# A change to a kernel

A Trainium2 kernel in raw Bass. Each change is traced through the code before it is run; then its result is given, and at the end why.

## The inputs

From the reference program:

~~~python
kernel_name = 'mk_flamingo_gated_d1_seqx_r4_4ac406'
~~~

The reference program's inputs, by name, type and shape:

~~~text
x: float32 [128, 128, 256]
ctx_1024: float32 [128, 128, 256]
fside_Bx16xSxS2_0: float32 [128, 16, 128, 128]
g_xattn: float32 [1]
g_ffn: float32 [1]
L0_xattn_Wq: float32 [256, 256]
L0_xattn_bq: float32 [256]
L0_xattn_Aq: float32 [8, 256]
L0_xattn_Bq: float32 [256, 8]
L0_xattn_Wk: float32 [256, 256]
L0_xattn_bk: float32 [256]
L0_xattn_Ak: float32 [8, 256]
L0_xattn_Bk: float32 [256, 8]
L0_xattn_Wv: float32 [256, 256]
L0_xattn_bv: float32 [256]
L0_xattn_Av: float32 [8, 256]
L0_xattn_Bv: float32 [256, 8]
L0_ffn_Wg: float32 [256, 8]
L0_ffn_bg: float32 [8]
L0_ffn_W1: float32 [8, 256, 256]
L0_ffn_b1: float32 [8, 256]
L0_ffn_W2: float32 [8, 256, 256]
L0_ffn_b2: float32 [8, 256]
~~~

## The kernel

This version passes the check below. Parts that the changes do not touch are left out, as marked.

~~~python
from contextlib import ExitStack
import concourse.bass as bass
from concourse import mybir
F32 = mybir.dt.float32
I32 = mybir.dt.int32
BF16 = mybir.dt.bfloat16
ALU = mybir.AluOpType
ACT = mybir.ActivationFunctionType
AX = mybir.AxisListType
P = 128
N = 128
HID = 256
KC = HID // P
HEADS = 16
D = HID // HEADS
RANK = 8
LORA = 16.0 / RANK
EXPERTS = 8
EPS = 1e-5
TOKENS = N * P
U = 8
FT = 256
HALVES = FT // P
TILES = 72
FU = 8
NO_TOKEN = 1 << 20
STRIDE = TOKENS + FT
DUMMY = EXPERTS * STRIDE
ROW = 272
KINDS = 2 * EXPERTS
CELL = 32
STRIP = 32
STRIPS = P // STRIP
C_ID, C_TRI, C_ONE, C_IOTA, C_BASE = 0, 128, 256, 384, 416
C_HALF = 448
C_ODD, C_EVEN = 449, 450
C_END = 451
R_M = 0
R_J = R_M + EXPERTS * (TOKENS // FT)
R_J256 = R_J + TILES * KINDS
R_A = R_J256 + TILES
R_E = R_A + KINDS
R_END = R_E + EXPERTS
class At:
    def __init__(self, i, k, width):
        self.i, self.k, self.width = i, k, width
    def slot(self, m):
        return self.k % m
    def n(self, mul=1, add=0):
        v = self.k * mul + add
        return self.i * (self.width * mul) + v
    def per(self, m, mul=1, add=0):
        v = (self.k // m) * mul + add
        return self.i * (self.width // m * mul) + v
    def minus(self, lag):
        return At(self.i, self.k - lag, self.width)
    def reached(self, least):
        return not isinstance(self.i, int) or self.i * self.width + self.k >= least
def run_steps(eng, first, last, width, loop_rounds, body, heads=None):
    a, b = loop_rounds
    for s in range(first, a * width):
        body(0, s)
    with eng.bass.Fori(a, b, engines=bass.OrderedEngineSet([eng.engine]), head_slot=heads) as i:
        for k in range(width):
            body(i, k)
    for s in range(b * width, last + 1):
        body(0, s)
def flamingo_block(nc, x, ctx_in, bias, g_xattn, g_ffn, wqT, bq, aq, bqT, wkT, bk, ak, bkT, wvT, bv, av, bvT,
                   wg, bg, w1, w2, b2, consts, row_consts, ids_const, out):
    ctx = ExitStack()
    with ctx:
        def sb(name, shape, dt=F32):
            return ctx.enter_context(nc.sbuf_tensor(name, shape, dt))
        def sem(name):
            return ctx.enter_context(nc.semaphore(name))
        rows_dram = nc.dram_tensor("rows_dram", (DUMMY + FT, ROW), F32, kind="Internal").ap()
        b2_dram = nc.dram_tensor("b2_dram", (EXPERTS, 3, HID), BF16, kind="Internal").ap()
        cst = sb("cst", [P, C_END])
        row = sb("row", [1, R_END])
        ids8 = sb("ids8", [P, 8])
        vacant = sb("vacant", [P, 2 * ROW])
        ident, tri, ones = cst[:, C_ID:C_ID + P], cst[:, C_TRI:C_TRI + P], cst[:, C_ONE:C_ONE + P]
        minus_half = cst[:, C_HALF:C_HALF + 1]
        half_rows = [cst[:, C_EVEN:C_EVEN + 1], cst[:, C_ODD:C_ODD + 1]]
        iota = cst[:, C_IOTA:C_IOTA + 32].rearrange("p (j e) -> p j e", e=EXPERTS)
        ebase = cst[:, C_BASE:C_BASE + 32].rearrange("p (j e) -> p j e", e=EXPERTS)
        W = {w: sb(f"w{w}", [P, KC, HID]) for w in "qkv"}
        A = {w: sb(f"a{w}", [RANK, HID]) for w in "qkv"}
        B = {w: sb(f"b{w}", [RANK, HID]) for w in "qkv"}
        bq_col = sb("bq_col", [P, KC])
        bk_col = sb("bk_col", [P, KC])
        bk_half = sb("bk_half", [P, 2, KC])
        bv_row, bv_rest = sb("bv_row", [1, HID]), sb("bv_rest", [1, HID])
# ... lines 94 to 96 left out
        bg_all = sb("bg_all", [P, EXPERTS])
        wg_sb = sb("wg_sb", [P, KC, EXPERTS])
# ... lines 99 to 104 left out
        XT = sb("XT", [P, 2, 2 * KC, 2 * P])
        QT = sb("QT", [P, 2, KC, 2 * P])
        KT = sb("KT", [P, 2, KC, 2, 2, P])
        V = sb("V", [P, 8, HEADS, CELL])
        PT = sb("PT", [P, 2, HEADS * P])
        OT = sb("OT", [P, HEADS // 4 * P])
        negmax = sb("negmax", [P, 2, HEADS])
        rden = sb("rden", [P, HEADS])
        x2n = sb("x2n", [P, 8, ROW])
        xn2, x2id = x2n[:, :, 0:HID], x2n[:, :, HID]
        ln = x2n[:, :, HID + 1:HID + 9].rearrange("p t (n c) -> p t n c", c=4)
        x2 = sb("x2", [P, 2, HID])
        x2T = sb("x2T", [P, 2, KC, P])
        st, mv = sb("st", [P, 2, 6]), sb("mv", [P, 2, 2])
        ve = sb("ve", [P, 2])
        L = sb("L", [P, 4, EXPERTS])
        lmax, key, pick = sb("lmax", [P, 4]), sb("key", [P, 4, EXPERTS]), sb("pick", [P, 4])
        OH = sb("OH", [P, 4, EXPERTS])
        CNT = sb("CNT", [P, 5, EXPERTS])
        where = sb("where", [P, 4, EXPERTS])
        slot_f = sb("slot_f", [P, 4])
        slot_i = sb("slot_i", [P, 2, 4], I32)
# ... lines 127 to 147 left out
        b2_parts = sb("b2_parts", [EXPERTS, 3, HID], BF16)
        og = sb("og", [P, 2, HALVES, HID])
        x2g = sb("x2g", [P, 2, HALVES, HID])
        inv = sb("inv", [P, 8, HALVES])
        bank = [ctx.enter_context(nc.psum_tensor(f"bank{i}", [P, 512], F32)) for i in range(8)]
        b_s, b_t = bank[0:4], bank[4:6]
        b_x, b_o = bank[6], bank[7]
        b_v, b_x2 = b_s[2], b_s[3]
        o_ps = b_o[:].rearrange("p (h c) -> p h c", c=CELL)
        log_ps = o_ps[:, 0, D + 4:D + 4 + EXPERTS]
        pos_ps = o_ps[:, 1:HEADS:4, D + 4:D + 4 + EXPERTS]
        s_set, s_warm, s_ones = sem("s_set"), sem("s_warm"), sem("s_ones")
        s_bv, bv_in, s_b2, b2_out = sem("s_bv"), sem("bv_in"), sem("s_b2"), sem("b2_out")
        vacant_ok, vacant_out, tail_out = sem("vacant_ok"), sem("vacant_out"), sem("tail_out")
        s_setp, s_setd, s_seta, s_setg = sem("s_setp"), sem("s_setd"), sem("s_seta"), sem("s_setg")
        x_in = [sem(f"x_in{i}") for i in range(8)]
        ctx_inn = [sem(f"ctx_in{i}") for i in range(4)]
        bias_in = [sem(f"bias_in{i}") for i in range(4)]
        st_ok, mv_ok = [sem(f"st_ok{i}") for i in range(2)], [sem(f"mv_ok{i}") for i in range(2)]
# ... lines 167 to 171 left out
        s_ready, s_used, max_ok, sub_ok = sem("s_ready"), sem("s_used"), sem("max_ok"), sem("sub_ok")
        tr_ready, pt_ready = sem("tr_ready"), sem("pt_ready")
        o_ready, y_ok = sem("o_ready"), sem("y_ok")
        ot_ready, ot_evac = sem("ot_ready"), sem("ot_evac")
        rden_ok, x2_ok = sem("rden_ok"), sem("x2_ok")
        x2_out = [sem(f"x2_out{i}") for i in range(8)]
        x2t_ready, x2t_evac = sem("x2t_ready"), sem("x2t_evac")
        l_ok, lmax_ok, lt_ok, key_ok, pick_ok, oh_ok, cnt0_ok, cnt_ok = (
            sem(t) for t in ("l_ok", "lmax_ok", "lt_ok", "key_ok", "pick_ok", "oh_ok", "cnt0_ok", "cnt_ok"))
        id_ok = sem("id_ok")
        pos_ok, where_ok, slotf_ok, slot_ok = (sem(t) for t in ("pos_ok", "where_ok", "slotf_ok", "slot_ok"))
        c_ready, s_tab, tab_ok = sem("c_ready"), sem("s_tab"), sem("tab_ok")
        w1_in = [sem(f"w1_in{i}") for i in range(4)]
        w2_in = [sem(f"w2_in{i}") for i in range(4)]
        ids_ok, inv_ok, x2g_ok = sem("ids_ok"), sem("inv_ok"), sem("x2g_ok")
        xg_in = [sem(f"xg_in{i}") for i in range(8)]
        gt_ready, gt_evac, h_ready, h_ok, y_ready, og_ok = (
            sem(t) for t in ("gt_ready", "gt_evac", "h_ready", "h_ok", "y_ready", "og_ok"))
        og_out = [sem(f"og_out{i}") for i in range(2)]
        SETUP_DMAS = 21
        WARM = 24
        SETUP_OPS = 15
# ... lines 194 to 197 left out
        LOOP = (2, N // U - 1)
        FIRST, LAST = -6, N + 8
        FLOOP = (1, TILES // FU - 1)
        FFIRST, FLAST = -3, TILES + 1
        block = ctx.enter_context(nc.Block())
        def seq(i, k, lag):
            t = At(i, k - lag, U)
            if isinstance(i, int) and not 0 <= i * U + k - lag < N:
                return None
            return t
        def tile(i, k, lag):
            t = At(i, k - lag, FU)
            if isinstance(i, int) and not 0 <= i * FU + k - lag < TILES:
                return None
            return t
        def norms_at(i, k):
            which = [n for n, lag in enumerate((-5, 2)) if seq(i, k, lag)]
            return (which[0], which[-1] + 1) if which else None
        @block.sync
        def _(sp):
            def load(dst, src):
                sp.dma_start(dst, src).then_inc(s_set, 16)
# ... lines 220 to 244 left out
            def step(i, k):
                t = seq(i, k, -6)
                if t:
                    if t.reached(4):
                        sp.wait_ge(xt_ready, t.n(1, -3))
                        sp.nop(nofuse=True)
                    sp.dma_start(ctx_sb[:, t.slot(4), :], ctx_seq[t.n()]).then_inc(ctx_inn[t.slot(4)], 16)
                if t:
                    if t.reached(8):
                        sp.wait_ge(x2_ok, t.n(1, -7))
                        sp.nop(nofuse=True)
                        sp.wait_ge(xn_ok, t.n(1, -7))
                        sp.nop(nofuse=True)
                    sp.dma_start(x_sb[:, t.slot(8), :], x_seq[t.n()]).then_inc(x_in[t.slot(8)], 16)
                t = seq(i, k, -3)
                if t:
                    if t.reached(4):
                        sp.wait_ge(tr_ready, t.n(4, -12))
                        sp.nop(nofuse=True)
                    for h in range(0, HEADS, 8):
                        sp.dma_start(sc[:, t.slot(4), h * P:(h + 8) * P].rearrange("p (h k) -> p h k", h=8),
                                     bias_seq[t.n(), :, h:h + 8, :]).then_inc(bias_in[t.slot(4)], 16)
# ... lines 267 to 303 left out
        def _(pool):
# ... lines 305 to 308 left out
            def subtract_max(t, h):
                pool.wait_ge(max_ok, t.n(2, h + 1))
                s = sc[:, t.slot(4), 1024 * h:1024 * h + 1024].rearrange("p (h k) -> p h k", h=8)
                m = negmax[:, t.slot(2), 8 * h:8 * h + 8].unsqueeze(2).broadcast_to([P, 8, P])
                nc.gpsimd.tensor_tensor(s, s, m, ALU.add).then_inc(sub_ok, 1)
            def step(i, k):
                cur = seq(i, k, 0)
                if cur:
                    subtract_max(cur, 0)
                    subtract_max(cur, 1)
                norms = norms_at(i, k)
                if norms:
                    a, b = norms
                    here, row = At(i, k, U), (k - 2) % 8
                    ahead, done = seq(i, k, -5), seq(i, k, 2)
                    if done and done.reached(8):
                        pool.wait_ge(x2_out[row], done.per(8, 16))
                    if ahead:
                        pool.wait_ge(mv_ok[0], ahead.n(1, 1))
                    if done:
                        pool.wait_ge(mv_ok[1], done.n(1, 1))
                    pool.nop(nofuse=True)
                    nc.gpsimd.tensor_scalar(ve[:, a:b], mv[:, a:b, 1], EPS, None, ALU.add).then_inc(ve_ok, 1)
                    pool.wait_ge(ve_ok, here.n(1, 6))
                    nc.gpsimd.tensor_tensor(ln[:, row, a:b, 0], ve[:, a:b], minus_half.broadcast_to([P, b - a]),
                                            ALU.pow).then_inc(rs_ok, 1)
                    pool.wait_ge(rs_ok, here.n(1, 6))
                    pool.nop(nofuse=True)
                    for n in range(a, b):
                        nc.gpsimd.tensor_scalar(ln[:, row, n, 1:2], ln[:, row, n, 0:1], mv[:, n, 0:1], -1.0,
                                                ALU.mult, ALU.mult).then_inc(shift_ok[n], 1)
                t = seq(i, k, 9)
                if t:
                    pool.wait_ge(slot_ok, t.per(4, 1, 1))
                    pool.wait_ge(id_ok, t.per(4, 1, 1))
                    pool.wait_ge(xn2_ok, t.n(1, 1))
                    pool.nop(nofuse=True)
                    g, j = t.k // 4 % 2, t.slot(4)
                    nc.gpsimd.indirect_dma_start(
                        rows_dram, bass.IndirectOffsetOnAxis(ap=slot_i[:, g, j:j + 1], axis=0),
                        x2n[:, t.slot(8), :], None).then_inc(x2_out[t.slot(8)], 16)
            run_steps(pool, FIRST, LAST, U, LOOP, step)
            def fstep(i, k):
                t = tile(i, k, 2)
                if t:
                    pool.wait_ge(ids_ok, t.n(1, 1))
                    pool.wait_ge(og_ok, t.n(1, 1))
                    pool.nop(nofuse=True)
                    for a in range(HALVES):
                        nc.gpsimd.indirect_dma_start(
                            out_rows, bass.IndirectOffsetOnAxis(ap=ids[:, t.slot(8), a:a + 1], axis=0),
                            og[:, t.slot(2), a, :], None, bounds_check=TOKENS - 1, oob_is_err=False
                        ).then_inc(og_out[t.slot(2)], 16)
            run_steps(pool, FFIRST, FLAST, FU, FLOOP, fstep)
        @block.tensor
        def _(pe):
# ... lines 365 to 376 left out
            def scores(t):
                pair, sq = t.k // 2 % 2, t.slot(2)
                if sq == 0:
                    pe.wait_ge(q_evac, t.per(2, 1, 1))
                    pe.wait_ge(k_evac, t.per(2, 1, 1))
                if t.reached(1):
                    pe.wait_ge(s_used, t.n(4))
                for c in range(KC):
                    for j in range(STRIPS):
                        rows = slice(STRIP * j, STRIP * j + STRIP)
                        ins = mm(b_s[j][:, 2 * P * c:2 * P * c + 2 * P], QT[rows, pair, c, P * sq:P * sq + P],
                                 KT[rows, pair, c, sq].rearrange("p e k -> p (e k)"), start=True, stop=True,
                                 tile_position=(STRIP * j, 0))
                        if c == KC - 1:
                            ins.then_inc(s_ready, 1)
            def turn(t, q):
                if q % 2 == 0:
                    pe.wait_ge(sub_ok, t.n(2, q // 2 + 1))
                if q >= 2 or t.reached(1):
                    pe.wait_ge(pt_ready, t.n(4, q - 1))
                for h in range(4):
                    o = 512 * q + P * h
                    ins = nc.tensor.transpose(b_t[q % 2][:, P * h:P * h + P], sc[:, t.slot(4), o:o + P], ident)
                ins.then_inc(tr_ready, 1)
            def project(w, t, first, ready):
                pe.wait_ge(xt_evac, t.n(1, 2))
                for o in range(KC):
                    for c in range(KC):
                        ins = mm(b_s[o][:, 0:2 * P], W[w][:, c, o * P:o * P + P],
                                 XT[:, t.k // 2 % 2, first + c, :], start=(c == 0), stop=(c == KC - 1))
                    ins.then_inc(ready, 1)
            def step(i, k):
                nxt, val, qry, ky, cur, prev, fin, old, gate, grp = (
                    seq(i, k, lag) for lag in (-4, -3, -2, -1, 0, 1, 2, 3, 4, 5))
                was_gate = seq(i, k, 5)
                if cur:
                    pe.wait_ge(v_evac, val.n() if val else N)
                    if gate:
                        pe.wait_ge(x2t_evac, gate.n(1, 1))
                    scores(cur)
                if fin:
                    pe.wait_ge(pt_ready, fin.n(4, 4))
                    pe.wait_ge(xt_evac, nxt.n() if nxt else N)
                    for h in range(HEADS):
                        j = h % 4
                        ins = mm(b_x[CELL * j:CELL * j + CELL, P * (h // 4):P * (h // 4) + P],
                                 V[:, fin.slot(8), h, :], PT[:, fin.slot(2), P * h:P * h + P],
                                 start=True, stop=True, tile_position=(0, CELL * j))
                    ins.then_inc(ot_ready, 1)
                if prev:
                    turn(prev, 0)
                    turn(prev, 1)
                if cur and (qry or ky):
                    pe.wait_ge(s_used, cur.n(4, 2))
                if qry and qry.slot(2) == 0:
                    if qry.reached(2):
                        pe.wait_ge(k_evac, qry.per(2))
                    project("q", qry, 0, q_ready)
                if ky and ky.slot(2) == 0:
                    pe.wait_ge(q_evac, ky.per(2, 1, 1))
                    project("k", ky, KC, k_ready)
                if prev:
                    turn(prev, 2)
                    turn(prev, 3)
                ins = None
                if old:
                    pe.wait_ge(x2_ok, old.n(1, 1))
                elif was_gate:
                    pe.wait_ge(l_ok, was_gate.n(1, 1))
                if fin:
                    pe.wait_ge(ot_evac, fin.n(1, 1))
                    for g in range(HEADS // 4):
                        ins = nc.tensor.transpose(b_o[:, P * g:P * g + P], OT[:, P * g:P * g + P], ident)
                if gate:
                    pe.wait_ge(x2t_evac, gate.n(1, 1))
                    for c in range(KC):
                        ins = mm(log_ps, x2T[:, gate.slot(2), c, :], wg_sb[:, c, :],
                                 start=(c == 0), stop=(c == KC - 1))
                if grp and grp.slot(4) == 3:
                    pe.wait_ge(cnt_ok, grp.per(4, 4, 4))
                    mm(pos_ps, tri, OH[:], start=True, stop=False)
                    ins = mm(pos_ps, ones, CNT[:, 0:4, :], start=False, stop=True)
                if ins:
                    ins.then_inc(o_ready, 1)
                if val:
                    pair, tok = val.k // 2 % 2, P * val.slot(2)
                    pe.wait_ge(xt_evac, val.n(1, 1))
                    if cur:
                        pe.wait_ge(s_used, cur.n(4, 3))
                    elif val.reached(1):
                        pe.wait_ge(v_evac, val.n())
                    mm(b_v[:, 0:HID], top3[:], bv_rows[:], start=True, stop=False)
                    for c in range(KC):
                        ins = mm(b_v[:, 0:HID], XT[:, pair, KC + c, tok:tok + P], W["v"][:, c, :],
                                 start=False, stop=(c == KC - 1))
                    ins.then_inc(v_ready, 1)
                if old:
                    pe.wait_ge(xn2_ok, old.n(1, 1))
                    if cur:
                        pe.wait_ge(s_used, cur.n(4, 4))
                    else:
                        pe.wait_ge(s_used, 4 * N)
                        pe.wait_ge(x2t_evac, old.n())
                    for c in range(KC):
                        ins = nc.tensor.transpose(b_x2[:, c * P:c * P + P],
                                                  xn2[:, old.slot(8), c * P:c * P + P], ident)
                    ins.then_inc(x2t_ready, 1)
                if nxt:
                    pe.wait_ge(xn_ok, nxt.n(1, 1))
                    pe.wait_ge(ctx_inn[nxt.slot(4)], nxt.per(4, 16, 16))
                    if nxt.reached(1):
                        pe.wait_ge(xt_evac, nxt.n())
                    if fin:
                        pe.wait_ge(ot_evac, fin.n(1, 1))
                    for c in range(KC):
                        nc.tensor.transpose(b_x[:, c * P:c * P + P],
# ... lines 493 to 498 left out
            pe.wait_ge(pos_ok, N // 4)
            mm(b_o[:, 0:EXPERTS], ones, CNT[:, 4, :], start=True, stop=True).then_inc(c_ready, 1)
            def fstep(i, k):
                t = tile(i, k, -1)
                if t:
                    pe.wait_ge(xg_in[t.slot(8)], t.per(8, 16, 16))
                    if t.reached(2):
                        pe.wait_ge(gt_evac, t.n(1, -1))
# ... lines 507 to 513 left out
                if t:
                    pe.wait_ge(gt_evac, t.n(1, 1))
                    pe.wait_ge(w1_in[t.slot(4)], t.per(4, 16, 16))
                    if t.reached(2):
                        pe.wait_ge(h_ok, t.n(1, -1))
# ... lines 519 to 525 left out
                if t:
                    pe.wait_ge(h_ok, t.n(1, 1))
                    pe.wait_ge(w2_in[t.slot(4)], t.per(4, 32, 32))
                    if t.reached(2):
                        pe.wait_ge(og_ok, t.n(1, -1))
# ... lines 531 to 539 left out
        def _(act):
            act.wait_ge(s_set, 16 * SETUP_DMAS)
            nc.scalar.activation(tg[:], g_raw[:], ACT.Tanh).then_inc(s_seta, 1)
            act.wait_ge(s_setd, SETUP_OPS)
            act.wait_ge(s_ones, 32)
            def queries(t):
                pair = t.k // 2 % 2
                if t.reached(4):
                    act.wait_ge(s_ready, t.n(4, -8))
                for o in range(KC):
                    act.wait_ge(q_ready, t.per(2, KC, o + 1))
                    ins = nc.scalar.activation(QT[:, pair, o, :], b_s[o][:, 0:2 * P],
                                               ACT.Identity, bias=bq_col[:, o:o + 1])
                ins.then_inc(q_evac, 1)
            def keys(t):
                pair = t.k // 2 % 2
                if t.reached(4):
                    act.wait_ge(s_ready, t.n(4, -8))
                for o in range(KC):
                    act.wait_ge(k_ready, t.per(2, KC, o + 1))
                    for e in range(2):
                        ins = nc.scalar.activation(
                            KT[:, pair, o, :, e, :], b_s[o][:, 0:2 * P].rearrange("p (s k) -> p s k", s=2),
                            ACT.Identity, bias=bk_half[:, e, o:o + 1], scale=half_rows[e])
                ins.then_inc(k_evac, 1)
            def normalise(t, n, row, rows, dst, done, turned):
                act.wait_ge(shift_ok[n], t.n(1, 1))
                if t.reached(2):
                    act.wait_ge(turned, t.n(1, -1))
                nc.scalar.activation(dst, rows, ACT.Identity, bias=ln[:, row, n, 1:2],
                                     scale=ln[:, row, n, 0:1]).then_inc(done, 1)
            def probs(t, q):
                act.wait_ge(tr_ready, t.n(4, q + 1))
                if q == 0 and t.reached(2):
                    act.wait_ge(ot_ready, t.n(1, -1))
                nc.scalar.activation(PT[:, t.slot(2), 512 * q:512 * q + 512], b_t[q % 2][:],
                                     ACT.Exp).then_inc(pt_ready, 1)
            def step(i, k):
                nxt, val, qry, ky, prev, fin, old = (seq(i, k, lag) for lag in (-4, -3, -2, -1, 1, 2, 3))
                if old:
                    normalise(old, 1, (k - 3) % 8, x2[:, old.slot(2), :], xn2[:, old.slot(8), :], xn2_ok, x2t_ready)
                if nxt:
                    normalise(nxt, 0, (k - 3) % 8, x_sb[:, nxt.slot(8), :], xn[:, nxt.slot(2), :], xn_ok, xt_ready)
                if fin:
                    act.wait_ge(ot_ready, fin.n(1, 1))
                    if fin.reached(1):
                        act.wait_ge(o_ready, fin.n())
                    nc.scalar.copy(OT[:], b_x[:]).then_inc(ot_evac, 1)
                if prev:
                    probs(prev, 0)
                    probs(prev, 1)
                if qry and qry.slot(2) == 0:
                    queries(qry)
                if ky and ky.slot(2) == 0:
                    keys(ky)
                if prev:
                    probs(prev, 2)
                    probs(prev, 3)
                if val:
                    act.wait_ge(v_ready, val.n(1, 1))
                    if val.reached(8):
                        act.wait_ge(ot_ready, val.n(1, -7))
                    nc.scalar.copy(V[:, val.slot(8), :, 0:D],
                                   b_v[:, 0:HID].rearrange("p (h d) -> p h d", d=D)).then_inc(v_evac, 1)
                if old:
                    act.wait_ge(x2t_ready, old.n(1, 1))
                    if old.reached(2):
                        act.wait_ge(o_ready, old.n(1, 1))
                    nc.scalar.copy(x2T[:, old.slot(2)], b_x2[:, 0:HID].rearrange("p (c t) -> p c t", t=P)
                                   ).then_inc(x2t_evac, 1)
                if nxt:
                    pair, tok = nxt.k // 2 % 2, P * nxt.slot(2)
                    act.wait_ge(xt_ready, nxt.n(1, 1))
                    if nxt.reached(4):
                        act.wait_ge(k_ready, nxt.per(2, KC, -KC))
                    nc.scalar.copy(XT[:, pair, :, tok:tok + P],
                                   b_x[:].rearrange("p (c t) -> p c t", t=P)).then_inc(xt_evac, 1)
            run_steps(act, FIRST, LAST, U, LOOP, step)
            def fstep(i, k):
                t = tile(i, k, -1)
                if t:
                    act.wait_ge(gt_ready, t.n(1, 1))
                    if t.reached(2):
                        act.wait_ge(h_ready, t.n(1, -1))
                    nc.scalar.copy(xgT[:, t.slot(2)], bank[t.slot(2)][:].rearrange("p (c t) -> p c t", t=FT)
                                   ).then_inc(gt_evac, 1)
                t = tile(i, k, 0)
                if t:
                    act.wait_ge(h_ready, t.n(1, 1))
                    if t.reached(2):
                        act.wait_ge(y_ready, t.n(1, -1))
                    for o in range(KC):
                        ins = nc.scalar.activation(hT[:, t.slot(2), o, :],
# ... lines 633 to 637 left out
        def _(dve):
            nc.vector.memset(xgT[:], 0.0).then_inc(s_warm, 1)
            for n in range(8):
                for h in range(0, HEADS, 4):
                    nc.vector.memset(V[:, n, h:h + 4, :], 1.0).then_inc(s_ones, 1)
            dve.wait_ge(s_set, 16 * SETUP_DMAS)
            dve.wait_ge(s_setp, 1)
            dve.wait_ge(s_seta, 1)
            for n, w in enumerate("qkv"):
                nc.vector.scalar_tensor_tensor(out=W[w][:], in0=bank[n][:].rearrange("p (c h) -> p c h", c=KC),
                                               scalar=LORA, in1=W[w][:], op0=ALU.mult, op1=ALU.add).then_inc(s_setd, 1)
            nc.vector.memset(CNT[:], 0.0).then_inc(s_setd, 1)
            nc.vector.memset(zero16[:], 0.0).then_inc(s_setd, 1)
            nc.vector.memset(full[:], 0.0).then_inc(s_setd, 1)
            nc.vector.memset(vacant[:], 0.0).then_inc(vacant_ok, 1)
            dve.wait_ge(vacant_ok, 1)
            nc.vector.memset(vacant[:].rearrange("p (a r) -> p a r", a=HALVES)[:, :, HID], float(NO_TOKEN)
                             ).then_inc(vacant_ok, 1)
            nc.vector.memset(vacant[:].rearrange("p (a r) -> p a r", a=HALVES)[:, :, HID + 5], 1.0
                             ).then_inc(vacant_ok, 1)
            dve.wait_ge(s_setg, 1)
            nc.vector.tensor_copy(x2id, ids8[:]).then_inc(s_setd, 1)
            dve.wait_ge(s_setd, 7)
            nc.vector.tensor_scalar(W["q"][:], W["q"][:], D ** -0.5, None, ALU.mult).then_inc(s_setd, 1)
            nc.vector.tensor_scalar(bq_col[:], bq_col[:], D ** -0.5, None, ALU.mult).then_inc(s_setd, 1)
            nc.vector.tensor_scalar(W["v"][:], W["v"][:], tg[:, 0:1], None, ALU.mult).then_inc(s_setd, 1)
            nc.vector.tensor_scalar(bv_row[:], bv_row[:], tg[0:1, 0:1], None, ALU.mult).then_inc(s_setd, 1)
            nc.vector.memset(top3[:], 0.0).then_inc(s_setd, 1)
            for e in range(2):
                nc.vector.tensor_scalar(bk_half[:, e, :], bk_col[:], half_rows[e], None, ALU.mult).then_inc(s_setd, 1)
            dve.wait_ge(s_setd, 14)
            nc.vector.memset(top3[0:3, :], 1.0).then_inc(s_setd, 1)
# ... lines 670 to 675 left out
            dve.wait_ge(s_bv, 3)
            nc.vector.tensor_tensor(bv_parts[:, 2, :], bv_rest[:], bv_parts[:, 1, :], ALU.subtract).then_inc(s_bv, 1)
            nc.vector.tensor_copy(b2_parts[:, 0, :], b2_all[:]).then_inc(s_b2, 1)
            dve.wait_ge(s_b2, 1)
            nc.vector.tensor_tensor(b2_rest[:], b2_all[:], b2_parts[:, 0, :], ALU.subtract).then_inc(s_b2, 1)
            dve.wait_ge(s_b2, 2)
            nc.vector.tensor_copy(b2_parts[:, 1, :], b2_rest[:]).then_inc(s_b2, 1)
            dve.wait_ge(s_b2, 3)
            nc.vector.tensor_tensor(b2_parts[:, 2, :], b2_rest[:], b2_parts[:, 1, :], ALU.subtract).then_inc(s_b2, 1)
            def add_bias(t, q):
                if q == 0:
                    dve.wait_ge(bias_in[t.slot(4)], t.per(4, 32, 32))
                dve.wait_ge(s_ready, t.n(4, q + 1))
                s = sc[:, t.slot(4), 512 * q:512 * q + 512]
                nc.vector.tensor_tensor(s, b_s[q][:], s, ALU.add).then_inc(s_used, 1)
            def row_max(t, h):
                dve.wait_ge(s_used, t.n(4, 2 * h + 2))
                if h == 0 and t.reached(2):
                    dve.wait_ge(sub_ok, t.n(2, -2))
                nc.vector.tensor_reduce(
                    negmax[:, t.slot(2), 8 * h:8 * h + 8],
                    sc[:, t.slot(4), 1024 * h:1024 * h + 1024].rearrange("p (h k) -> p h k", h=8),
                    AX.X, ALU.max, negate=True).then_inc(max_ok, 1)
            def stats(t, n):
                if t and n == 0:
                    if t.reached(1):
                        dve.wait_ge(mv_ok[0], t.n())
                    dve.wait_ge(x_in[t.slot(8)], t.per(8, 16, 16))
                    nc.vector.bn_stats(st[:, 0, :], x_sb[:, t.slot(8), :]).then_inc(st_ok[0], 1)
                if t and n == 1:
                    if t.reached(1):
                        dve.wait_ge(mv_ok[1], t.n())
                    dve.wait_ge(x2_ok, t.n(1, 1))
                    nc.vector.bn_stats(st[:, 1, :], x2[:, t.slot(2), :]).then_inc(st_ok[1], 1)
            def aggregate(t, n):
                if t:
                    dve.wait_ge(st_ok[n], t.n(1, 1))
                    if t.reached(1):
                        dve.wait_ge(shift_ok[n], t.n())
                    dve.nop(nofuse=True)
                    nc.vector.bn_aggr(mv[:, n, :], st[:, n, :]).then_inc(mv_ok[n], 1)
            def pick_experts(t):
                g = t.per(4, 1, 1)
                dve.wait_ge(l_ok, t.n(1, 1))
                nc.vector.tensor_reduce(lmax[:], L[:], AX.X, ALU.max).then_inc(lmax_ok, 1)
                dve.wait_ge(lmax_ok, g)
                nc.vector.tensor_tensor(key[:], L[:], lmax[:].unsqueeze(2).broadcast_to([P, 4, EXPERTS]),
                                        ALU.is_lt).then_inc(lt_ok, 1)
                dve.wait_ge(lt_ok, g)
                nc.vector.scalar_tensor_tensor(out=key[:], in0=key[:], scalar=float(2 * EXPERTS), in1=iota,
                                               op0=ALU.mult, op1=ALU.add).then_inc(key_ok, 1)
                dve.wait_ge(key_ok, g)
                nc.vector.tensor_reduce(pick[:], key[:], AX.X, ALU.min).then_inc(pick_ok, 1)
                dve.wait_ge(pick_ok, g)
                nc.vector.tensor_tensor(OH[:], iota, pick[:].unsqueeze(2).broadcast_to([P, 4, EXPERTS]),
                                        ALU.is_equal).then_inc(oh_ok, 1)
                nc.vector.tensor_copy(CNT[:, 0, :], CNT[:, 4, :]).then_inc(cnt0_ok, 1)
                dve.wait_ge(oh_ok, g)
                dve.wait_ge(cnt0_ok, g)
                for j in range(4):
                    nc.vector.tensor_tensor(CNT[:, j + 1, :], CNT[:, j, :], OH[:, j, :], ALU.add).then_inc(cnt_ok, 1)
                    dve.wait_ge(cnt_ok, t.per(4, 4, j + 1))
            def list_slots(t):
                g = t.per(4, 1, 1)
                dve.wait_ge(pos_ok, g)
                nc.vector.tensor_tensor(where[:], where[:], OH[:], ALU.mult).then_inc(where_ok, 1)
                dve.wait_ge(where_ok, g)
                nc.vector.tensor_reduce(slot_f[:], where[:], AX.X, ALU.add).then_inc(slotf_ok, 1)
                dve.wait_ge(slotf_ok, g)
                nc.vector.tensor_copy(slot_i[:, t.k // 4 % 2, :], slot_f[:]).then_inc(slot_ok, 1)
                h = t.slot(8) - 3
                nc.vector.tensor_scalar(x2id[:, h:h + 4], x2id[:, h:h + 4], float(8 * P), None, ALU.add).then_inc(id_ok, 1)
            def step(i, k):
                cur, done, gate, ahead = seq(i, k, 0), seq(i, k, 2), seq(i, k, 4), seq(i, k, -5)
                grp, was_grp = seq(i, k, 5), seq(i, k, 6)
                here = At(i, k, U)
                if grp and grp.slot(4) == 3:
                    pick_experts(grp)
                if was_grp and was_grp.slot(4) == 3:
                    list_slots(was_grp)
                if cur:
                    add_bias(cur, 0)
                    add_bias(cur, 1)
                    row_max(cur, 0)
                    add_bias(cur, 2)
                    add_bias(cur, 3)
                    row_max(cur, 1)
                if here.reached(2) and (gate or done or grp):
                    dve.wait_ge(o_ready, here.n(1, -1))
                    if gate:
                        if gate.slot(4) == 0 and gate.reached(4):
                            dve.wait_ge(oh_ok, gate.per(4))
                        nc.vector.tensor_tensor(L[:, gate.slot(4), :], log_ps, bg_all[:], ALU.add).then_inc(l_ok, 1)
                    if grp and grp.slot(4) == 3:
                        nc.vector.tensor_tensor(where[:], pos_ps, ebase, ALU.add).then_inc(pos_ok, 1)
                    if done:
                        nc.vector.reciprocal(rden[:], o_ps[:, :, D]).then_inc(rden_ok, 1)
                        stats(ahead, 0)
                        dve.wait_ge(rden_ok, done.n(1, 1))
                        y = o_ps[:, :, 0:D]
                        nc.vector.tensor_tensor(y, y, rden[:].unsqueeze(2).broadcast_to([P, HEADS, D]),
                                                ALU.mult).then_inc(y_ok, 1)
                        aggregate(ahead, 0)
                        dve.wait_ge(y_ok, done.n(1, 1))
                        if done.reached(2):
                            dve.wait_ge(xn2_ok, done.n(1, -1))
                        nc.vector.tensor_tensor(x2[:, done.slot(2), :].rearrange("p (h d) -> p h d", d=D), y,
                                                x_sb[:, done.slot(8), :].rearrange("p (h d) -> p h d", d=D),
                                                ALU.add).then_inc(x2_ok, 1)
                if not done:
                    stats(ahead, 0)
                    aggregate(ahead, 0)
                stats(done, 1)
                aggregate(done, 1)
            run_steps(dve, FIRST, LAST, U, LOOP, step, {dve.engine: 0})
            made = [0]
            def link(ins):
                made[0] += 1
                ins.then_inc(s_tab, 1)
                dve.wait_ge(s_tab, made[0])
            M = TOKENS // FT
# ... lines 797 to 826 left out
            def fstep(i, k):
                t = tile(i, k, 2)
                if t:
                    dve.wait_ge(y_ready, t.n(1, 1))
                    if t.reached(2):
                        dve.wait_ge(og_out[t.slot(2)], t.per(2, 16 * HALVES))
                    dve.wait_ge(x2g_ok, t.n(HALVES, HALVES))
                    nc.vector.scalar_tensor_tensor(out=og[:, t.slot(2)].rearrange("p a h -> p (a h)"),
                                                   in0=bank[6 + t.slot(2)][:], scalar=tg[:, 1:2],
                                                   in1=x2g[:, t.slot(2)].rearrange("p a h -> p (a h)"),
                                                   op0=ALU.mult, op1=ALU.add).then_inc(og_ok, 1)
                t = tile(i, k, -1)
                if t:
                    dve.wait_ge(xg_in[t.slot(8)], t.per(8, 16, 16))
                    nc.vector.tensor_copy(ids[:, t.slot(8), :], xg[:, t.slot(8), :, HID]).then_inc(ids_ok, 1)
                    nc.vector.reciprocal(inv[:, t.slot(8), :], xg[:, t.slot(8), :, HID + 5]).then_inc(inv_ok, 1)
# ... lines 843 to 852 left out
def kernel(**inputs):
# ... lines 854 to 857 left out
    def chunks(m):
        return np.ascontiguousarray(m.reshape(KC, P, -1).transpose(1, 0, 2))
# ... lines 860 to 863 left out
    def strips(m):
        m = m.reshape(-1, STRIPS, KC, 2, D).transpose(0, 2, 1, 3, 4)
        return np.ascontiguousarray(m.reshape(-1, HID))
# ... lines 867 to 879 left out
    arrays["b2"] = a["L0_ffn_b2"]
    c = np.zeros((P, C_END), np.float32)
    c[:, C_ID:C_ID + P] = np.eye(P)
    c[:, C_TRI:C_TRI + P] = np.triu(np.ones((P, P)), 1)
    c[:, C_ONE:C_ONE + P] = 1
    c[:, C_HALF] = -0.5
    c[:, C_ODD] = np.arange(P) // D % 2
    c[:, C_EVEN] = 1 - c[:, C_ODD]
    c[:, C_IOTA:C_IOTA + 32] = np.tile(np.arange(EXPERTS), 4)
    c[:, C_BASE:C_BASE + 32] = np.tile(np.arange(EXPERTS) * STRIDE, 4)
    r = np.zeros((1, R_END), np.float32)
    r[0, R_M:R_J] = np.tile((np.arange(TOKENS // FT) + 1) * FT, EXPERTS)
    r[0, R_J:R_J256] = np.repeat(np.arange(TILES), KINDS)
    r[0, R_J256:R_A] = np.arange(TILES) * FT
    r[0, R_A:R_E] = STRIDE
    r[0, R_A + EXPERTS - 1] = -(EXPERTS - 1) * STRIDE
    r[0, R_E:R_END] = np.arange(EXPERTS) * STRIDE
    arrays["consts"], arrays["row_consts"] = c, r
    arrays["ids_const"] = (np.arange(P)[:, None] + P * np.arange(8)[None, :] - 8 * P).astype(np.float32)
    nc = bacc.Bacc("TRN2", target_bir_lowering=False, num_devices=1)
    order = ["x", "ctx_in", "bias", "g_xattn", "g_ffn", "wqT", "bq", "aq", "bqT", "wkT", "bk", "ak", "bkT",
             "wvT", "bv", "av", "bvT", "wg", "bg", "w1", "w2", "b2", "consts", "row_consts", "ids_const"]
    aps = [nc.dram_tensor(f"in_{n}", arrays[n].shape, mybir.dt.from_np(arrays[n].dtype), kind="ExternalInput").ap()
           for n in order]
    out = nc.dram_tensor("out_0", (N, P, HID), F32, kind="ExternalOutput").ap()
# ... lines 905 to 908 left out
~~~

## The check

Each version is built for the chip and then run in the instruction-level simulator with its race detector on. The run must end, and the outputs must be finite and agree with the reference within bounds. A version can fail by a data race, a semaphore race, a deadlock, NaN or inf, wrong values, a read of memory that it has not written, or a refusal by the build. The simulator fills memory that was never written with NaN and refuses most reads of bytes that still belong to an earlier tile.

## Change 1, to the kernel above

~~~diff
--- before.py
+++ after.py
@@ -34,7 +34,8 @@
 C_ID, C_TRI, C_ONE, C_IOTA, C_BASE = 0, 128, 256, 384, 416
 C_HALF = 448
 C_ODD, C_EVEN = 449, 450
-C_END = 451
+C_TAKE = 451
+C_END = 483
 R_M = 0
 R_J = R_M + EXPERTS * (TOKENS // FT)
 R_J256 = R_J + TILES * KINDS
@@ -81,6 +82,7 @@
         vacant = sb("vacant", [P, 2 * ROW])
         ident, tri, ones = cst[:, C_ID:C_ID + P], cst[:, C_TRI:C_TRI + P], cst[:, C_ONE:C_ONE + P]
         minus_half = cst[:, C_HALF:C_HALF + 1]
+        take = cst[:, C_TAKE:C_TAKE + 32]
         half_rows = [cst[:, C_EVEN:C_EVEN + 1], cst[:, C_ODD:C_ODD + 1]]
         iota = cst[:, C_IOTA:C_IOTA + 32].rearrange("p (j e) -> p j e", e=EXPERTS)
         ebase = cst[:, C_BASE:C_BASE + 32].rearrange("p (j e) -> p j e", e=EXPERTS)
@@ -114,7 +116,9 @@
         xn2, x2id = x2n[:, :, 0:HID], x2n[:, :, HID]
         ln = x2n[:, :, HID + 1:HID + 9].rearrange("p t (n c) -> p t n c", c=4)
         x2 = sb("x2", [P, 2, HID])
-        x2T = sb("x2T", [P, 2, KC, P])
+        x2T = sb("x2T", [P, 8, KC, P])
+        LT = sb("LT", [P, P])
+        wg_pad = sb("wg_pad", [P, KC, CELL])
         st, mv = sb("st", [P, 2, 6]), sb("mv", [P, 2, 2])
         ve = sb("ve", [P, 2])
         L = sb("L", [P, 4, EXPERTS])
@@ -154,7 +158,8 @@
         b_x, b_o = bank[6], bank[7]
         b_v, b_x2 = b_s[2], b_s[3]
         o_ps = b_o[:].rearrange("p (h c) -> p h c", c=CELL)
-        log_ps = o_ps[:, 0, D + 4:D + 4 + EXPERTS]
+        log_ps = o_ps[:, 0:HEADS:4, D + 4:D + 4 + EXPERTS]
+        b_lt = b_t[1][:, 0:P]
         pos_ps = o_ps[:, 1:HEADS:4, D + 4:D + 4 + EXPERTS]
         s_set, s_warm, s_ones = sem("s_set"), sem("s_warm"), sem("s_ones")
         s_bv, bv_in, s_b2, b2_out = sem("s_bv"), sem("bv_in"), sem("s_b2"), sem("b2_out")
@@ -179,6 +184,7 @@
         l_ok, lmax_ok, lt_ok, key_ok, pick_ok, oh_ok, cnt0_ok, cnt_ok = (
             sem(t) for t in ("l_ok", "lmax_ok", "lt_ok", "key_ok", "pick_ok", "oh_ok", "cnt0_ok", "cnt_ok"))
         id_ok = sem("id_ok")
+        lt_ready, lt_evac, s_wg = sem("lt_ready"), sem("lt_evac"), sem("s_wg")
         pos_ok, where_ok, slotf_ok, slot_ok = (sem(t) for t in ("pos_ok", "where_ok", "slotf_ok", "slot_ok"))
         c_ready, s_tab, tab_ok = sem("c_ready"), sem("s_tab"), sem("tab_ok")
         w1_in = [sem(f"w1_in{i}") for i in range(4)]
@@ -389,11 +395,13 @@
                                  tile_position=(STRIP * j, 0))
                         if c == KC - 1:
                             ins.then_inc(s_ready, 1)
-            def turn(t, q):
+            def turn(t, q, lt=None):
                 if q % 2 == 0:
                     pe.wait_ge(sub_ok, t.n(2, q // 2 + 1))
                 if q >= 2 or t.reached(1):
                     pe.wait_ge(pt_ready, t.n(4, q - 1))
+                if q == 1 and lt:
+                    pe.wait_ge(lt_evac, lt.per(4, 1, 1))
                 for h in range(4):
                     o = 512 * q + P * h
                     ins = nc.tensor.transpose(b_t[q % 2][:, P * h:P * h + P], sc[:, t.slot(4), o:o + P], ident)
@@ -414,6 +422,18 @@
                     if gate:
                         pe.wait_ge(x2t_evac, gate.n(1, 1))
                     scores(cur)
+                if gate and gate.slot(4) == 3:
+                    if fin:
+                        pe.wait_ge(pt_ready, fin.n(4, 4))
+                    if not gate.reached(4):
+                        pe.wait_ge(s_wg, 2)
+                    pe.wait_ge(x2t_evac, gate.n(1, 1))
+                    for c in range(KC):
+                        for j in range(4):
+                            ins = mm(b_lt[CELL * j:CELL * j + CELL, :], wg_pad[:, c, :],
+                                     x2T[:, (gate.k - 3 + j) % 8, c, :], start=(c == 0), stop=(c == KC - 1),
+                                     tile_position=(0, CELL * j))
+                    ins.then_inc(lt_ready, 1)
                 if fin:
                     pe.wait_ge(pt_ready, fin.n(4, 4))
                     pe.wait_ge(xt_evac, nxt.n() if nxt else N)
@@ -425,7 +445,7 @@
                     ins.then_inc(ot_ready, 1)
                 if prev:
                     turn(prev, 0)
-                    turn(prev, 1)
+                    turn(prev, 1, gate if gate and gate.slot(4) == 3 else None)
                 if cur and (qry or ky):
                     pe.wait_ge(s_used, cur.n(4, 2))
                 if qry and qry.slot(2) == 0:
@@ -442,16 +462,14 @@
                 if old:
                     pe.wait_ge(x2_ok, old.n(1, 1))
                 elif was_gate:
-                    pe.wait_ge(l_ok, was_gate.n(1, 1))
+                    pe.wait_ge(l_ok, was_gate.per(4, 1, 1) if was_gate.slot(4) == 3 else was_gate.per(4))
                 if fin:
                     pe.wait_ge(ot_evac, fin.n(1, 1))
                     for g in range(HEADS // 4):
                         ins = nc.tensor.transpose(b_o[:, P * g:P * g + P], OT[:, P * g:P * g + P], ident)
-                if gate:
-                    pe.wait_ge(x2t_evac, gate.n(1, 1))
-                    for c in range(KC):
-                        ins = mm(log_ps, x2T[:, gate.slot(2), c, :], wg_sb[:, c, :],
-                                 start=(c == 0), stop=(c == KC - 1))
+                if gate and gate.slot(4) == 3:
+                    pe.wait_ge(lt_evac, gate.per(4, 1, 1))
+                    ins = mm(log_ps, LT[:], take, start=True, stop=True)
                 if grp and grp.slot(4) == 3:
                     pe.wait_ge(cnt_ok, grp.per(4, 4, 4))
                     mm(pos_ps, tri, OH[:], start=True, stop=False)
@@ -575,7 +593,12 @@
                 nc.scalar.activation(PT[:, t.slot(2), 512 * q:512 * q + 512], b_t[q % 2][:],
                                      ACT.Exp).then_inc(pt_ready, 1)
             def step(i, k):
-                nxt, val, qry, ky, prev, fin, old = (seq(i, k, lag) for lag in (-4, -3, -2, -1, 1, 2, 3))
+                nxt, val, qry, ky, prev, fin, old, gate = (seq(i, k, lag) for lag in (-4, -3, -2, -1, 1, 2, 3, 4))
+                if gate and gate.slot(4) == 3:
+                    act.wait_ge(lt_ready, gate.per(4, 1, 1))
+                    if gate.reached(4):
+                        act.wait_ge(l_ok, gate.per(4))
+                    nc.scalar.copy(LT[:], b_lt).then_inc(lt_evac, 1)
                 if old:
                     normalise(old, 1, (k - 3) % 8, x2[:, old.slot(2), :], xn2[:, old.slot(8), :], xn2_ok, x2t_ready)
                 if nxt:
@@ -603,9 +626,9 @@
                                    b_v[:, 0:HID].rearrange("p (h d) -> p h d", d=D)).then_inc(v_evac, 1)
                 if old:
                     act.wait_ge(x2t_ready, old.n(1, 1))
-                    if old.reached(2):
-                        act.wait_ge(o_ready, old.n(1, 1))
-                    nc.scalar.copy(x2T[:, old.slot(2)], b_x2[:, 0:HID].rearrange("p (c t) -> p c t", t=P)
+                    if old.reached(8):
+                        act.wait_ge(lt_ready, old.per(4, 1, -1))
+                    nc.scalar.copy(x2T[:, old.slot(8)], b_x2[:, 0:HID].rearrange("p (c t) -> p c t", t=P)
                                    ).then_inc(x2t_evac, 1)
                 if nxt:
                     pair, tok = nxt.k // 2 % 2, P * nxt.slot(2)
@@ -647,6 +670,7 @@
                 nc.vector.scalar_tensor_tensor(out=W[w][:], in0=bank[n][:].rearrange("p (c h) -> p c h", c=KC),
                                                scalar=LORA, in1=W[w][:], op0=ALU.mult, op1=ALU.add).then_inc(s_setd, 1)
             nc.vector.memset(CNT[:], 0.0).then_inc(s_setd, 1)
+            nc.vector.memset(wg_pad[:], 0.0).then_inc(s_wg, 1)
             nc.vector.memset(zero16[:], 0.0).then_inc(s_setd, 1)
             nc.vector.memset(full[:], 0.0).then_inc(s_setd, 1)
             nc.vector.memset(vacant[:], 0.0).then_inc(vacant_ok, 1)
@@ -682,6 +706,8 @@
             nc.vector.tensor_copy(b2_parts[:, 1, :], b2_rest[:]).then_inc(s_b2, 1)
             dve.wait_ge(s_b2, 3)
             nc.vector.tensor_tensor(b2_parts[:, 2, :], b2_rest[:], b2_parts[:, 1, :], ALU.subtract).then_inc(s_b2, 1)
+            dve.wait_ge(s_wg, 1)
+            nc.vector.tensor_copy(wg_pad[:, :, 0:EXPERTS], wg_sb[:]).then_inc(s_wg, 1)
             def add_bias(t, q):
                 if q == 0:
                     dve.wait_ge(bias_in[t.slot(4)], t.per(4, 32, 32))
@@ -716,7 +742,7 @@
                     nc.vector.bn_aggr(mv[:, n, :], st[:, n, :]).then_inc(mv_ok[n], 1)
             def pick_experts(t):
                 g = t.per(4, 1, 1)
-                dve.wait_ge(l_ok, t.n(1, 1))
+                dve.wait_ge(l_ok, g)
                 nc.vector.tensor_reduce(lmax[:], L[:], AX.X, ALU.max).then_inc(lmax_ok, 1)
                 dve.wait_ge(lmax_ok, g)
                 nc.vector.tensor_tensor(key[:], L[:], lmax[:].unsqueeze(2).broadcast_to([P, 4, EXPERTS]),
@@ -762,10 +788,11 @@
                     row_max(cur, 1)
                 if here.reached(2) and (gate or done or grp):
                     dve.wait_ge(o_ready, here.n(1, -1))
-                    if gate:
-                        if gate.slot(4) == 0 and gate.reached(4):
+                    if gate and gate.slot(4) == 3:
+                        if gate.reached(4):
                             dve.wait_ge(oh_ok, gate.per(4))
-                        nc.vector.tensor_tensor(L[:, gate.slot(4), :], log_ps, bg_all[:], ALU.add).then_inc(l_ok, 1)
+                        nc.vector.tensor_tensor(L[:], log_ps, bg_all[:].unsqueeze(1).broadcast_to([P, 4, EXPERTS]),
+                                                ALU.add).then_inc(l_ok, 1)
                     if grp and grp.slot(4) == 3:
                         nc.vector.tensor_tensor(where[:], pos_ps, ebase, ALU.add).then_inc(pos_ok, 1)
                     if done:
@@ -887,6 +914,8 @@
     c[:, C_EVEN] = 1 - c[:, C_ODD]
     c[:, C_IOTA:C_IOTA + 32] = np.tile(np.arange(EXPERTS), 4)
     c[:, C_BASE:C_BASE + 32] = np.tile(np.arange(EXPERTS) * STRIDE, 4)
+    for j in range(4):
+        c[CELL * j:CELL * j + EXPERTS, C_TAKE + EXPERTS * j:C_TAKE + EXPERTS * j + EXPERTS] = np.eye(EXPERTS)
     r = np.zeros((1, R_END), np.float32)
     r[0, R_M:R_J] = np.tile((np.arange(TOKENS // FT) + 1) * FT, EXPERTS)
     r[0, R_J:R_J256] = np.repeat(np.arange(TILES), KINDS)
~~~

### Trace

1. The diff in order.
 - Constants: `C_TAKE = 451`, `C_END = 483`; `take` is `cst[:, 451:483]`.
 - SBUF: `x2T` goes from 2 to 8 slots, `LT` [128,128] and `wg_pad` [128,2,32] are new.
 - PSUM views: `log_ps` is now heads 0,4,8,12 of `b_o`, [128,4,8]; `b_lt` is columns 0:128 of `b_t[1]`.
 - Semaphores: `lt_ready`, `lt_evac`, `s_wg`.
 - PE: `turn` gains an `lt_evac` wait; a block of eight matmuls into `b_lt` for gates with slot 3; the `was_gate` wait counts groups; the per-sequence gate matmul becomes one `take` matmul per group.
 - ACT: copies `b_lt` to `LT`; the `x2T` slot and its reuse wait change.
 - DVE: fills `wg_pad`; `pick_experts` waits `l_ok >= g`; one add fills all of `L` per group.
 - Host: `take` gets four 8x8 identities.

2. Who writes the new operands? `wg_pad` is zeroed (`s_wg` 1), then columns 0:8 are copied from `wg_sb` (`s_wg` 2) after `wait_ge(s_wg, 1)`. The first group on PE waits `s_wg` 2. The DVE copy comes after `wait_ge(s_set, ...)`. `take` lies inside `consts`, whose host array is sized by `C_END`; its load is in the left-out part of the kernel.

3. `x2T` slots. ACT writes `old.slot(8)`. The group at gate 7 reads `(7 - 3 + j) % 8` = 4..7; gate 3 reads 0..3. In the loop at k=3, `gate.k` is -1, giving (-4+j)%8 = 4..7, which agrees with sequence 8i-1. For reuse, sequence 8 overwrites slot 0 and waits `lt_ready >= 8//4 - 1` = 1, the group 0..3. Sequence 12 waits 2. The data are ready through `x2t_evac >= gate+1`. These accesses are ordered.

4. `b_lt` shares `b_t[1]` with the score transposes. Before writing, PE waits `pt_ready >= 4*fin+4`, so ACT has read the previous q=3 contents. ACT copies after `lt_ready`, and `turn(prev, 1, ...)` waits `lt_evac` before rewriting that bank. `turn(prev, 0)` meanwhile writes `b_t[0]`, another bank, so ACT and PE do not collide.

5. Do the interleaved accumulations (c outside, j inside) spoil each other's bits? The four outputs lie in four 32-partition quadrants; the Trainium skill (PSUM page) states that a first matmul clears the bank only over the quadrants it writes, and that groups in different quadrants are independent. Each chain stays whole.

6. The arithmetic: `LT[32j+e, token]` times `take[32j+e, 8j+e] = 1` gives `out[token, 8j+e]`, matching [j,e] of `log_ps`. Rows 8..31 of each strip are zero from the padding. The columns 20:28 of heads 0,4,8,12 miss `pos_ps` (heads 1,5,9,13) and column 16 of each head. The values agree.

7. `LT` and `L` reuse. ACT waits `l_ok >= gate.per(4)`, which is 1 for gate 7; the first group's `l_ok` follows the `take` matmul that read `LT`. DVE waits `oh_ok >= gate.per(4)` before overwriting `L`. `pick_experts` at the next step waits `l_ok >= g`. All counts are per group and consistent.

8. ACT order in a steady step, for example s=15 (gate 11): ACT waits `lt_ready` 3 first. PE reaches that block needing `pt_ready` of fin and `x2t_evac` of gate, both from ACT's step 14. No cycle arises there.

9. The removed matmul carried something besides data: it set `ins`, which drives `if ins: ins.then_inc(o_ready, 1)`. DVE still waits `o_ready >= here.n(1, -1)`, that is s-1, whenever `gate or done or grp`. Does PE still increment once every step? First trips: s=2 has fin 0, so `o_ready` is 1 and DVE at s=2 wants 1. s=3 gives 2. Through s=129 (fin 127) every step has a fin, reaching 128; DVE at s=129 wants 128. The body of the run is in balance.

10. The tail, s=130 on PE: fin would be 128, absent. `old` is 127, so only a wait is made. Gate is 126, slot 2, so the new `if gate and gate.slot(4) == 3` is false. grp is 125, slot 1. `ins` stays `None` after its reset, so `o_ready` stays 128. In the version before, gate 126 incremented it to 129. DVE at s=130 has `gate` 126, which is an object and true, so it waits for 129.

11. Can PE go on without DVE? At s=131 gate is 127, slot 3. PE waits `x2t_evac >= 128`, which rests on `xn2_ok` 128 and hence on DVE's step 129, finished apart from nothing further: `stats(done, 1)` and `aggregate(done, 1)` for 127 precede DVE's step 130. The `was_gate` is 126, so `l_ok >= 31`, met at s=127. `lt_evac` 32 comes from ACT with `l_ok >= 31`. PE therefore issues the `take` matmul and `o_ready` becomes 129. DVE's step 130 then passes, doing no `L` add since slot is 2.

12. DVE at s=131: gate 127, wait `o_ready >= 130`. The only remaining increment is PE's s=132, where grp is 127, slot 3. There `old` is absent and `was_gate` is 127, so PE first waits `l_ok >= 31 + 1 = 32`. The 32nd `l_ok` is the `L` add of DVE at s=131, which sits behind its wait for 130. PE's `cnt_ok >= 128` also needs `pick_experts` at DVE's s=132. Each engine waits on the other for ever.

13. Could an unseen line raise `o_ready`? The left-out lines of the PE step finish the `nxt` transposes, and `nxt` is absent at s=130 to 132. Nothing printed adds an increment. Even without the cycle, DVE's s=132 wait of 131 exceeds the total of 130.

14. SBUF growth is about 7 KiB per partition (`x2T` 6 KiB, `LT` 512 B, `wg_pad` 256 B, `cst` 128 B); the total cannot be formed because allocations are left out.

15. Weighing: data, banks and reuse close, while the `o_ready` count loses the step s=130, and this holds on every schedule. The forecast is a deadlock at the end of the first phase, PE at s=132 on `l_ok` 32 and DVE at s=131 on `o_ready` 130. An overflow of SBUF is the only earlier risk and has no support in the printed lines.

Verdict before the run: it deadlocks (chance of passing: 3 in 100).

### Result

The version deadlocked.

~~~text
DeadlockException: Deadlock detected!
simulate(): machine quiescent with 10 timeline(s) still parked — deadlock:
  Core 0: PE waits for DVE, DVE waits for PE.
  The program has branches, so an instruction said to be still to come may never run.
  Core 0: PE is stuck at I-5792 (EventSemaphore, just before kernel.py:475): l_ok (Sem170) is 31 and must be >= 32. DVE I-9281 (TensorTensor, kernel.py:794) would add 1, but comes 1 instruction after I-9280, where DVE is stuck.
  Core 0: DVE is stuck at I-9280 (EventSemaphore, just before kernel.py:794): o_ready (Sem154) is 129 and must be >= 130. PE I-5794 (Matmult, kernel.py:476) would add 1, but comes 2 instructions after I-5792, where PE is stuck.
  Core 0: PL is stuck at I-2589 (EventSemaphore, just before kernel.py:353): slot_ok (Sem185) is 31 and must be >= 32. DVE I-9310 (TensorCopy, kernel.py:771) would add 1, but comes 17 instructions after I-9280, where DVE is stuck.
  Core 0: ACT is stuck at I-7534 (TensorCopy, kernel.py:647): gt_ready (Sem208) is 0 and must be >= 1. PE I-5801 (Matmult, kernel.py:528) would add 1, but comes 7 instructions after I-5792, where PE is stuck; 23 more instructions would add to it.
~~~

## Trying a fix

Steps 10 to 13 found it: PE at s=132 waits for l_ok 32 (31 held), and DVE at s=131 waits for o_ready 130 (129 held), because s=130 adds nothing. The wait, `here.n(1, -1)`, must be one lower wherever `done` is absent.

~~~diff
--- before.py
+++ after.py
@@ -788,5 +788,5 @@
                     row_max(cur, 1)
                 if here.reached(2) and (gate or done or grp):
-                    dve.wait_ge(o_ready, here.n(1, -1))
+                    dve.wait_ge(o_ready, here.n(1, -1 if done else -2))
                     if gate and gate.slot(4) == 3:
                         if gate.reached(4):
~~~

DVE now waits for 128, 129 and 130 at s=130, 131 and 132, exactly the counts that PE reaches. The 129th increment belongs to the `take` matmul and the 130th to the position matmul, so both reads stay ordered. Every step through s=129 keeps its wait, since `done` is present there or the branch is skipped. The remaining risk is a value or memory fault in the later phase that the deadlock hid; its lines are partly left out. Chance of passing: 90 in 100.

The patched version passed the check.

The patch cures the fault: the run completes with DVE waiting for 128, 129 and 130 at steps 130 to 132, the counts PE reaches. Where `done` is present the patched wait is the same as before. The patched version was not run on a chip. No overlap and no part of the change is given up. The condition `gate or done or grp` could also be narrowed so that step 130, which reads nothing from `b_o`, skips the wait; steps 131 and 132 would still need the lower count.

## Why change 1 failed

The rule is counting, from the code: in step s, a wait for s-1 stands for PE's own step s only if PE raises `o_ready` exactly once in each step from 2 to s, step s included. Before the change, each gate's own matmul into `log_ps` set `ins` when `fin` was absent, so step 130 raised the count too. A chip would hang as well, since its semaphore waits follow the same counts; not run.

The trace in hindsight. The forecast was right. Steps 10 to 12 decided it, and they hold. Step 13's total of 130 against a last DVE wait of 131 also recounts: 128 from `fin`, one at step 131, one at step 132. Its remark on the left-out PE lines rests partly on unseen code, and the result bears it out. The load of `consts` in step 2 and the SBUF sum in step 14 were left open; the failing version built and ran to the tail, which settles the space, and the patched version passed with right values, which settles the load. No second fault showed.

To carry over. When an instruction is made to run in fewer steps, list the semaphores that it raised, also those it raised only by being the last instruction issued, and recount them in every step where the other producers can be absent, such as the head and the tail.
